# A change to a kernel

A Trainium2 kernel in raw Bass. Each change is traced through the code before it is run; then its result is given, and at the end why.

## The inputs

The reference program's inputs, by name, type and shape:

~~~text
x: float32 [8, 256, 128]
ctx_1024: float32 [8, 256, 128]
L0_attn_W_dkv: float32 [128, 32]
L0_attn_W_uk: float32 [32, 512]
L0_attn_W_uv: float32 [32, 512]
L0_attn_W_dq: float32 [128, 64]
L0_attn_W_uq: float32 [64, 512]
L0_attn_W_qr: float32 [64, 256]
L0_attn_W_kr: float32 [128, 32]
L0_attn_W_out: float32 [512, 128]
L0_attn_idx_wq: float32 [128, 256]
L0_attn_idx_wk: float32 [128, 64]
L0_attn_idx_w: float32 [4]
L0_attn_raw_delta: float32 [16]
L0_ffn_gate_w: float32 [8, 128]
L0_ffn_w1: float32 [8, 128, 512]
L0_ffn_b1: float32 [8, 512]
L0_ffn_w2: float32 [8, 512, 128]
L0_ffn_b2: float32 [8, 128]
~~~

## The kernel

This version passes the check below. Parts that the changes do not touch are left out, as marked.

~~~python
from contextlib import ExitStack
import numpy as np
import concourse.bass as bass
from concourse import mybir
from concourse.mybir import EngineType
ALU = mybir.AluOpType
ACT = mybir.ActivationFunctionType
F32 = mybir.dt.float32
BF16 = mybir.dt.bfloat16
U32 = mybir.dt.uint32
F32R = mybir.dt.float32r
I32 = mybir.dt.int32
AX = mybir.AxisListType.X
NB, L, DM = 8, 256, 128
# ... lines 15 to 17 left out
RH, RD = 16, 8
# ... lines 19 to 24 left out
SCALE = (DH + DR) ** -0.5
# ... lines 26 to 35 left out
GROUPS = tuple((b, most_tiles(b)) for b in ((0, 1), (2, 3), (4, 5)))
SORTED = sum(len(b) for b, _ in GROUPS)
DENSE = tuple(range(SORTED, NB))
UNITS = NE * len(DENSE)
GROUP_OF = [next(g for g, (b, _) in enumerate(GROUPS) if n in b) for n in range(SORTED)]
FIRST_TILE = [sum(n for _, n in GROUPS[:g]) for g in range(len(GROUPS) + 1)]
TILES = FIRST_TILE[-1]
LAST = len(GROUPS) - 1
NX, NW, NO, NG = 4, 4, 3, 2
W2_AT, B2_AT = FF + FF // 128, 2 * FF + FF // 128
WB = B2_AT + DM
MOST = 16
# ... lines 48 to 55 stand in the diff
    at, free = {}, [(step, s) for step in range(2, NB) for s in TILE_SLOTS] + [(NB, s) for s in END_SLOTS]
    for g, (batches, most) in enumerate(GROUPS):
        for k in range(-2, most + 1):
            here = next(p for p in free if p >= (batches[-1] + 2, FIRST_SLOT))
            free.remove(here)
            at[here] = (g, k)
    ends = {g: here for here, (g, k) in at.items()}
    gather, first, second, third = {}, {}, {}, {}
    for n in range(SORTED):
# ... lines 65 to 71 stand in the diff
TILE_AT, GATHER_AT, SUM_AT, MEAN_AT, NORM_AT = plan()
ALONE = min(k for (step, _), (g, k) in TILE_AT.items() if g == LAST and step == NB)
def constants():
    c = {}
    p = np.arange(128)
    c["ident"] = np.eye(128)
    c["key_no"] = np.stack([p, p % 64, 128 + p % 64], 1)
    def cut(t, n):
        s = np.arange(n)[None, :]
# ... lines 81 to 84 left out
    theta = 1.0 / 10000.0 ** (2.0 * np.arange(half) / DR)
    t = p[:, None] + 128 * np.arange(2)[None, :]
# ... lines 87 to 89 left out
    two = lambda a, b: np.stack([a, b], 3).reshape(128, -1)
# ... lines 91 to 93 left out
    rank = WIN + np.arange(FAR)
    ar = theta[np.arange(32) % half][:, None] * rank[None, :]
    sg = np.where(np.arange(32) < half, -1.0, 1.0)[:, None]
# ... lines 97 to 99 left out
    gam = 1.0 - np.exp(np.linspace(np.log(1 / 32.0), np.log(1 / 512.0), RH))
    base = (np.arange(0, RD, 2) + 0.4 * RD) / (1.4 * RD)
    inv = 1.0 / 10000.0 ** (np.arange(RD // 2) / (RD // 2))
    scale = base[None, None, :] ** (t[..., None] / 512.0)
# ... lines 104 to 107 left out
        return x.reshape(128, 2, 128)
    sign = np.tile([-1.0, 1.0], 64)
    for n, sc, d in (("q", scale, dec), ("k", 1 / scale, 1 / dec)):
        c["cos_" + n] = table(np.cos, sc, d).reshape(128, 256)
        c["sin_" + n] = (table(np.sin, sc, d) * sign).reshape(128, 256)
# ... lines 113 to 119 stand in the diff
        near = (r > 16 * par + q[:, None]) & (r <= 16 * par + 64 + q[:, None])
        far = np.arange(128)[None, :] // FAR == q[:, None] % 4
        c[f"hide{par}"] = np.where(np.concatenate([near, far], 1), 0, -1e30)
    c["expert_no"] = np.tile(np.arange(8.0), (128, 1))
    c["before"] = (p[:, None] < p[None, :]) * 1.0
    c["tile_row"] = np.tile(np.repeat(np.arange(MOST) * 1.0, NE), (128, 1))
    c["nothing"] = np.zeros((128, NE))
    for size in sorted({len(b) for b, _ in GROUPS}):
        c[f"row_start{size}"] = np.tile(np.arange(size * L // 128) * 128.0, (128, NE))
    return c
class Sig:
    def __init__(self, sem, per, lead=0):
        self.sem, self.per, self.lead = sem, per, lead
# ... lines 133 to 151 left out
class Inst:
    def __init__(self, n, par, half):
        self.n, self.par, self.half = n, par, half
        self.first, self.last = (isinstance(n, int) and n == k for k in (0, NB - 1))
# ... lines 156 to 160 left out
def build(nc, io, out):
    ctx = ExitStack()
    with ctx:
        sb = lambda name, shape, dt=F32: ctx.enter_context(nc.sbuf_tensor(name, shape, dt))
        pb = lambda name: ctx.enter_context(nc.psum_tensor(name, [128, 512], F32))
        def sig(name, per, lead=0):
            return Sig(ctx.enter_context(nc.semaphore(name)), per, lead)
        con = constants()
        cat, parts = {}, []
        at = 0
        for name, a in con.items():
            full = np.zeros((128, a.shape[1]), np.float32)
            full[:a.shape[0]] = a
            parts.append(full)
            cat[name] = (at, at + a.shape[1])
            at += a.shape[1]
        con_dram = nc.inline_tensor(np.concatenate(parts, 1), name="shape_constants").ap()
        xs_dram = [nc.dram_tensor(f"sorted_tokens{g}", [128 * n, DM], F32, kind="Internal").ap() for g, (_, n) in enumerate(GROUPS)]
        ys_dram = [nc.dram_tensor(f"expert_rows{g}", [128 * n, DM], F32, kind="Internal").ap() for g, (_, n) in enumerate(GROUPS)]
        slots_dram = nc.dram_tensor("far_slots", [2, (L - WIN) * FAR], BF16, kind="Internal").ap()
        cst = sb("cst", [128, at])
        C = lambda name, rows=128: cst[0:rows, cat[name][0]:cat[name][1]]
# ... lines 183 to 186 left out
        sm = sb("sm", [128, 4, 512])
        early_s = sm[:, :, :].rearrange("p a c -> p (a c)")
# ... lines 189 to 235 left out
        ots = sb("ots", [128, 2, L])
        xr, cn = sb("xr", [128, 2, 2, DM]), sb("cn", [128, 2, 2, DM])
        y, x1 = (sb(n, [128, 2, DM]) for n in ("y", "x1"))
        bst, mv = sb("bst", [128, 2, 6]), sb("mv", [128, 2, 2])
# ... lines 240 to 247 stand in the diff
        rT = sb("rT", [128, L])
        lg, ex, pr8 = (sb(n, [128, 2, NE]) for n in ("lg", "ex", "pr8"))
        mx2 = sb("mx2", [128, 3, 2])
        v8, i8, f8 = sb("v8", [128, NB, 2, 8]), sb("i8", [128, 2, 8], U32), sb("f8", [128, 2, 8])
        hm, hot = sb("hm", [128, 2, 2, 2, NE]), sb("hot", [128, 2, NE], BF16)
        before, ones = sb("before", [128, 128], BF16), sb("ones", [128, 128], BF16)
        taken, place = sb("taken", [128, NE]), sb("place", [128, 2, 2, NE])
        qq, qs, slot = sb("qq", [128, 4, NE]), sb("qs", [128, 4]), sb("slot", [128, NB, 4], U32)
        most = max(NE * len(b) * L // 128 for b, _ in GROUPS)
        flag, upto, row0 = sb("flag", [128, most]), sb("upto", [128, most]), sb("row0", [128, NE])
        past, owner = sb("past", [1, MOST, NE]), sb("owner", [1, MOST])
        lrow = sb("lrow", [1, len(GROUPS), MOST], I32)
# ... lines 260 to 272 left out
        bC = pb("bC")
# ... lines 274 to 311 left out
        c_freeA = sig("c_freeA", C_BY.count("A"), 1)
# ... lines 313 to 350 left out
        def program(stage_a, stage_b, stage_c, stage_d, tile_list, fetch, tile, collect, summed, means, normed, dense_first, dense_second, dense_end):
            listed = {GROUPS[g][0][-1] + 2: g for g in range(len(GROUPS))}
# ... lines 353 to 433 left out
        def _(sp):
# ... lines 435 to 442 left out
            load(d_delta, DELTA, (
                (dl[:, 0, 0:16], raw.broadcast_to([128, 16])),
                (dl[:, 0, 16:17], raw.rearrange("o (n k) -> o n k", k=1).broadcast_to([8, 16, 1])),
# ... lines 446 to 458 left out
            load(d_tables, TABLES, (
                (cst[:, at_[1]:], con_dram[:, at_[1]:]),
                (idxw[:, :], io["idx_w"].rearrange("(o n) -> o n", o=1).broadcast_to([128, NIH])),
            ))
            def stage_a(s, i):
# ... lines 464 to 474 left out
                if s == 17:
# ... lines 476 to 478 left out
                    sp.dma_start(sidx[:, :], row.rearrange("(o n) -> o n", o=1).broadcast_to([128, (L - WIN) * FAR])).then_inc(d_idx[i.par].sem, 16)
# ... lines 480 to 484 left out
            def stage_b(s, i):
# ... lines 486 to 495 left out
                if s == 3 and i.n == 1:
                    sp.wait_ge(s_zero.sem, 4)
                    for g, (_, n) in enumerate(GROUPS):
# ... lines 499 to 533 left out
            def fetch(g, k):
# ... lines 535 to 538 left out
                if k == 1:
                    sp.wait_ge(d_sent.sem, d_sent.at(GROUPS[g][0][-1], 64))
# ... lines 541 to 575 left out
        def _(pool):
# ... lines 577 to 680 left out
            def collect(n):
# ... lines 682 to 684 left out
                if n == GROUPS[g][0][0]:
                    done = FIRST_TILE[g] + GROUPS[g][1]
# ... lines 687 to 693 left out
            def tile_list(g):
                if g == 0:
                    pool.wait_ge(d_clear.sem, CLEARED)
                for n in GROUPS[g][0]:
# ... lines 698 to 709 left out
            def summed(n):
# ... lines 711 to 716 left out
                gates = v8[:, n, :, 0:2].rearrange("p t (r o) -> p r t o", o=1).broadcast_to([128, 2, 2, DM])
# ... lines 718 to 737 left out
        def _(pe):
            for s_ in (a_full, g_full, s_full, m_full, c_full, c_av, r_full):
                pe.sem_inc(s_.sem, s_.per * s_.lead)
            MM = nc.tensor.matmul
            ident = C("ident")
            def flip(dst, src, n, lo=0):
                return MM(dst, src, ident[lo:lo + n, lo:lo + n], is_transpose=True, start=True, stop=True)
            pe.wait_ge(d_weights.sem, WEIGHTS)
            for c in range(4):
                last = flip(bG[:, 64 * c:64 * c + 64], wuq[:, 128 * c:128 * c + 128], CQ)
            last.then_inc(w_full.sem, 1)
            for j, w in enumerate((wuk, wuv)):
                for c in range(4):
                    last = flip(bR[:, 32 * (4 * j + c):32 * (4 * j + c) + 32], w[:, 128 * c:128 * c + 128], CKV)
            last.then_inc(w_full.sem, 1)
            flip(bS[0:CQ, 0:128], wdq[:, :], 128)
            flip(bS[:, 128:136], gate[:, :], NE).then_inc(w_full.sem, 1)
            def absorb():
                pe.wait_ge(w_free.sem, 3)
                for h in range(NH):
                    lo = 64 * (h % 2)
                    last = MM((bM, bC)[h % 2][0:CQ, 32 * (h // 2):32 * (h // 2) + 32], wuqT[lo:lo + 64, h // 2, :], wukvT[lo:lo + 64, h // 2, :],
                              start=True, stop=True)
                last.then_inc(w_full.sem, 1)
            def query_weights():
                pe.wait_ge(d_out_weights.sem, OUT_WEIGHTS)
                pe.wait_ge(w_free.sem, 4)
                MM(bG[:, 0:256], wdqT[:, :], absq[:, :], start=True, stop=True)
                MM(bG[:, 256:512], wdqT[:, :], wqr[:, :], start=True, stop=True).then_inc(w_full.sem, 1)
            def out_weights():
                for j in range(2):
                    for h in range(j, NH, 2):
                        lo, r = 64 * j, 32 * (h % 4)
                        last = MM((bC, bH)[j][r:r + CKV, 128 * (h // 4):128 * (h // 4) + 128], wukvT[lo:lo + 64, 4 + h // 2, :],
# ... lines 772 to 774 left out
            def fill(products):
                for _ in range(products):
                    MM(bG[:, :], ident, wide, start=True, stop=True)
            held = {}
            def emptied_r():
# ... lines 780 to 785 left out
                if "flip" in held:
                    pe.wait_ge(t_xt.sem, t_xt.at(held["flip"], 1))
# ... lines 788 to 790 left out
            def stage_a(s, i):
# ... lines 792 to 799 left out
                if s == 0:
                    w = bank(0)
                    pe.wait_ge(d_x[p].sem, d_x[p].at(i.half, 16))
                    for t in range(2):
                        last = flip(w[:, 128 * t:128 * t + 128], xn[:, p, t, :], 128)
                    full(last)
                    if i.first:
                        absorb()
                if s == 1:
                    w = bank(1)
                    if i.first:
                        pe.wait_ge(d_late.sem, LATE)
                    pe.wait_ge(a_free.sem, a_free.at(i.n, 1))
                    for c in range(2):
                        last = MM(w[:, 192 * c:192 * c + 192], iwq[:, 128 * c:128 * c + 128], xT[:, 64:256],
                                  start=True, stop=True)
                    full(last)
                if s == 1.5:
                    w = bank(2)
                    full(MM(w[:, 0:192], iwk[:, :], xT[:, 0:192], start=True, stop=True))
                    if i.first:
                        query_weights()
                if s == 3:
                    pe.wait_ge(a_free.sem, a_free.at(i.n, 3))
                    both = bank(3), bank(4)
                    for c in range(2):
                        for r in range(2):
                            lo = 64 * r
                            last = MM(both[r][:, 128 * c:128 * c + 128], qiT[lo:lo + 64, c, 0:128], kiT[lo:lo + 64, 0:128],
# ... lines 829 to 831 left out
                if s == 4.5:
                    both = bank(5), bank(6)
                    for c in range(2):
                        for r in range(2):
                            lo = 64 * r
                            last = MM(both[r][0:64, 192 * c:192 * c + 192], qiT[lo:lo + 64, c, 128:192], kiT[lo:lo + 64, :],
# ... lines 838 to 840 left out
                if s in (5, 5.5):
                    if i.first:
                        pe.wait_ge(w_free.sem, 5)
                    for t in [int(2 * s) - 10]:
                        w = bank(7 + t)
                        full(MM(w[:, :], xT[:, 128 * t:128 * t + 128], wq_all[:, :], start=True, stop=True))
                if s == 6:
                    w = bank(9)
                    for t in range(2):
                        last = MM(w[:, 64 * t:64 * t + 64], xT[:, 128 * t:128 * t + 128], wkv[:, :], start=True, stop=True)
                    full(last)
                    if i.first:
                        out_weights()
                if s == 9:
                    w = bank(10)
                    pe.wait_ge(g_kv.sem, g_kv.at(i.n, 1))
                    for t in range(2):
                        last = flip(w[:, 128 * t:128 * t + 128], kdn[:, t, :], 128)
                    full(last)
                if s in (12, 12.5, 14, 14.5):
                    t = (int(s) - 12) // 2
                    pe.wait_ge(g_q.sem, g_q.at(i.n, t + 1))
                    for hg in [int(2 * s) % 2]:
                        w = bank(11 + 2 * t + hg)
                        for h in range(4):
                            last = flip(w[:, 128 * h:128 * h + 128], qn[:, t, 4 * hg + h, :], 128)
                        full(last)
            def gather(i, tile):
# ... lines 869 to 882 left out
                for n, (table, kt) in enumerate(products):
                    last = MM(w[0:96, :], table, oh[:, pair % 2, kt, SLOTS * (tile % 2):SLOTS * (tile % 2) + SLOTS],
                              start=(n == 0), stop=(n == len(products) - 1))
                last.then_inc(g_full.sem, 1)
            def scores(i, tile):
# ... lines 888 to 894 left out
                if tile < T0:
                    MM(bS[:, o:o + 96], q, kd[:, p, 0:96], start=True, stop=True).then_inc(s_full.sem, 1)
                    return
                k0 = 32 * ((tile - T0) // 2)
                MM(bS[:, o:o + 96], q, kd[:, p, k0:k0 + 96], start=True, stop=True, skip_group_check=True)
                pe.wait_ge(g_out.sem, g_out.at(i.n, g + 1))
                for c in range(4):
                    last = MM(bS[32 * c:32 * c + 32, o + 96:o + SW], qall[0:96, p, 128 * tile + 32 * c:128 * tile + 32 * c + 32],
                              gs[:, g % 2, 128 * c:128 * c + 128], start=True, stop=True, skip_group_check=True)
                last.then_inc(s_full.sem, 1)
            def far_latents(i, tile):
                g = tile - T0
                pe.wait_ge(d_lat[g % 2].sem, d_lat[g % 2].at(i.n, 16 * (g // 2 + 1)))
                flip(bM[:, LATENT:LATENT + 128], vstk[:, g % 2, :], 128)
            def turn(i, tile):
                pe.wait_ge(s_nrm.sem, s_nrm.at(i.n, tile + 1))
                w = ppn[:, tile % 2, :]
                if tile < T0:
                    return flip(bM[0:96, 0:128], w[:, 0:96], 128)
                flip(bM[:, 0:128], w[:, 0:128], 128)
                return flip(bM[:, 128:256], w[:, 96:SW], 128)
            def weigh(i, tile):
                g, p = tile - T0, i.par
                near = ckw[:, p, 0 if g < 0 else g // 2, :]
                for j in range(4):
                    last = MM(bM[32 * j:32 * j + 32, WEIGHED:WEIGHED + 32], near,
                              pts[0:96, 0:128].rearrange("p (q a b) -> p b a q", a=2, b=4)[:, j, :, :],
                              start=True, stop=True, skip_group_check=True)
                for c in range(4) if g >= 0 else ():
                    for j in range(4):
                        last = MM(bM[32 * j:32 * j + 32, WEIGHED:WEIGHED + 32].rearrange("p (a q) -> p a q", a=2)[:, :, 4 * c:4 * c + 4],
                                  vgs[:, 32 * c:32 * c + 32],
                                  pts[:, 128 + 32 * c:160 + 32 * c].rearrange("p (q a b) -> p b a q", a=2, b=4)[:, j, :, :],
                                  start=False, stop=True, skip_group_check=True)
                return last
            def stage_b(s, i):
                if s < 0:
                    return
# ... lines 933 to 946 stand in the diff
                s = int(s)
                if 1 <= s <= NT + 1:
                    pe.wait_ge(m_out.sem, m_out.at(i.n, s - 1))
                    pe.sem_inc(s_pass.sem, 1)
# ... lines 951 to 959 left out
            def stage_c(s, i):
# ... lines 961 to 965 left out
                def bank(use):
                    u = C_AT[use]
                    emptied(C_USES[u - 1][0], i.n if u >= 1 else i.n - 1)
                    return bC
                full = lambda ins: ins.then_inc(c_full.sem, 1)
                if s == 0:
                    w = bank("out")
                    pe.wait_ge(m_out.sem, m_out.at(i.n, 17))
                    for t in range(2):
                        for h in range(2):
                            last = MM(w[:, 128 * t:128 * t + 128], ots[:, h, 128 * t:128 * t + 128], wvo[:, h, :],
                                      start=(h == 0), stop=(h == 1))
                    full(last)
                if s in (-2, -1.5):
                    t = int(2 * s + 4)
                    if i.first and t == 0:
                        pe.wait_ge(w_free.sem, 7)
# ... lines 983 to 989 stand in the diff
                    full(MM(w[:, 0:128], rkn[:, 0, :], cn[:, p, 0, :], start=True, stop=True))
                if s == 4:
                    w = bank("query_dims")
                    pe.wait_ge(r_q.sem, r_q.at(i.n, 1))
                    full(flip(w[:, 0:128], rqn[:, 1, :], 128))
                if s in (9, 14):
# ... lines 996 to 999 left out
                    o = 256 + 128 * t
                    if t == 1:
                        MM(bR[:, o:o + 128], st[:, :], qT[:, :], start=True, stop=True, skip_group_check=True)
                    held["retained"] = (i.n, t + 1)
                    for v in range(4):
                        for g in range(4):
                            last = MM(bR[32 * g:32 * g + 32, o:o + 128], cnm[:, t, v, 32 * g:32 * g + 32],
                                      sm[:, g, 128 * v:128 * v + 128], start=(t == 0 and v == 0), stop=True,
                                      skip_group_check=True)
                    last.then_inc(c_av.sem, 1)
                if s in (4.5, 9):
                    t = s // 9
# ... lines 1012 to 1024 stand in the diff
                    for t in range(2):
                        last = flip(w[:, 128 * t:128 * t + 128], rT[:, 128 * t:128 * t + 128], 128)
                    full(last)
                if s == 17:
                    w = bank("tokens")
                    pe.wait_ge(c_x2.sem, c_x2.at(i.n, 1))
                    for t in range(2):
                        last = flip(w[:, 128 * t:128 * t + 128], x2[:, i.n, t, :], 128)
                    full(last)
            def stage_d(s, i):
                if s == 0:
                    pe.wait_ge(c_freeA.sem, c_freeA.at(i.n, C_BY.count("A")))
                    emptied_r()
                    for t in range(2):
                        last = MM(bR[:, 8 * t:8 * t + 8], x2T[:, i.par, 128 * t:128 * t + 128], gateT[:, :], start=True, stop=True)
# ... lines 1040 to 1043 left out
                elif s == 2:
                    pe.wait_ge(r_m.sem, r_m.at(i.n, 1))
                    emptied_r()
                    MM(bR[:, 24:32], before[:, :], hot[:, 1, :], start=True, stop=False, skip_group_check=True)
                    MM(bR[:, 24:32], ones[:, :], hot[:, 0, :], start=False, stop=True, skip_group_check=True)
                    MM(bR[:, 16:24], before[:, :], hot[:, 0, :], start=True, stop=True, skip_group_check=True)
                    MM(bR[:, 32:40], ones[:, :], hot[:, 0, :], start=True, stop=False, skip_group_check=True)
                    MM(bR[:, 32:40], ones[:, :], hot[:, 1, :], start=False, stop=True, skip_group_check=True).then_inc(r_full.sem, 1)
# ... lines 1052 to 1054 left out
            def turn_rows(g, k):
# ... lines 1056 to 1059 left out
                else:
                    if k < 2:
                        emptied_r()
                    held["flip"] = t
                flip(flip_bank(g, k), xs[:, t % NX, :], 128).then_inc(t_flip.sem, 1)
            def first(g, k):
# ... lines 1066 to 1071 left out
                for f in range(4):
                    last = MM(w[:, 128 * f:128 * f + 128], wt[:, t % NW, 128 * f:128 * f + 128], xt[:, t % 2, :],
                              start=True, stop=True)
                last.then_inc(t_first.sem, 1)
            def second(g, k):
# ... lines 1077 to 1084 left out
                for f in range(4):
                    last = MM(w[:, 0:128], ht[:, t % 2, f, :], wt[:, t % NW, W2_AT + 128 * f:W2_AT + 128 * f + 128],
# ... lines 1087 to 1090 left out
            def tile(g, k, q):
                n = GROUPS[g][1]
                if not alone(g, k):
# ... lines 1094 to 1097 left out
                    if q == 1 and 0 <= k + 1 < n:
                        first(g, k + 1)
                else:
                    if q == 0 and 0 <= k + 1 < n:
                        first(g, k + 1)
# ... lines 1103 to 1106 left out
            def dense_first(v):
                t = TILES + v
                pe.wait_ge(d_wt[t % NW].sem, d_wt[t % NW].at(t // NW, 16))
                for half in range(2):
# ... lines 1111 to 1115 left out
                    for f in range(2):
                        lo = 256 * half + 128 * f
                        last = MM(w[:, 256 * f:256 * f + 256], wt[:, t % NW, lo:lo + 128], x2T[:, DENSE[v // NE] % 2, :],
                                  start=True, stop=True)
                    last.then_inc(e_first.sem, 1)
            def dense_second(v):
# ... lines 1122 to 1127 left out
                for r in range(2):
                    for f in range(4):
                        last = MM(bW[v % 2][:, 128 * r:128 * r + 128], hs[:, v % 2, f, 128 * r:128 * r + 128],
# ... lines 1131 to 1144 left out
        def _(act):
            for s_ in (a_free, a_soft, own_aa, s_exp, s_nrm, m_out, c_freeA, c_ret, ln_rs, own_ac, r_ex, own_ad, f_rs):
                act.sem_inc(s_.sem, s_.per * s_.lead)
            AC = nc.scalar.activation
            copy = nc.scalar.copy
            act.wait_ge(d_delta.sem, DELTA)
            AC(dl[:, 1, :], dl[:, 0, :], ACT.Exp, scale=-1.0).then_inc(s_sin.sem, 1)
            act.wait_ge(s_dl.sem, 1)
            AC(dl[:, 4, :], dl[:, 2, :], ACT.Sin).then_inc(s_sin.sem, 1)
            AC(dl[:, 5, :], dl[:, 3, :], ACT.Sin).then_inc(s_sin.sem, 1)
            nc.scalar.preload_act_table_set("natural_log_exp_and_others")
            def empty(k, pairs):
                act.wait_ge(w_full.sem, k)
                for dst, src in pairs:
                    last = copy(dst, src)
# ... lines 1160 to 1163 left out
            def absorbed():
                act.wait_ge(w_full.sem, 4)
                heads = absq[:, :].rearrange("q (c j n) -> q j c n", j=2, n=CKV)
                for j in range(2):
                    last = AC(heads[:, j, :, :], (bM, bC)[j][0:CQ, 0:128].rearrange("q (c n) -> q c n", c=4), ACT.Copy,
                              scale=SCALE)
# ... lines 1170 to 1172 left out
            def stage_a(s, i):
                p = i.par
                full = lambda u: act.wait_ge(a_full.sem, a_full.at(i.n, u + 1))
                free = lambda ins: ins.then_inc(a_free.sem, 1)
                ring = lambda u: bW[(u + p) % 2]
                oa.batch(s, i.n)
                if s == 0:
                    full(0)
                    free(copy(xT[:, :], ring(0)[:, 0:256]))
                    if i.first:
                        absorbed()
                if s == 1:
                    full(1)
                    free(copy(qiT[:, :, :], ring(1)[:, 0:384].rearrange("p (c n) -> p c n", c=2)))
                if s == 1.5:
                    full(2)
                    free(copy(kiT[:, :], ring(2)[:, 0:192]))
                    if i.first:
                        empty(5, [(wq_all[:, :], bG[:, :])])
                if s == 3:
                    for r in range(2):
# ... lines 1194 to 1196 left out
                        free(AC(ra[:, r::2, :], ring(3 + r)[:, 0:256].rearrange("p (c n) -> p c n", c=2), ACT.Relu))
                if s == 4.5:
                    for r in range(2):
                        full(5 + r)
                        free(AC(rb[:, r::2, :], ring(5 + r)[0:64, 0:384].rearrange("p (c n) -> p c n", c=2), ACT.Relu))
                if s in (5, 5.5):
                    for t in [int(2 * s) - 10]:
# ... lines 1204 to 1207 left out
                        copy(qn[:, t, :, 0:32], w[:, 0:256].rearrange("p (h c) -> p h c", c=32))
                        k = oa.did(AC(pa[:, t, :], w[:, 256:512], ACT.Abs))
                        free(AC(pr[:, t, :], w[:, 256:512], ACT.Relu))
                        oa.wait(k)
                        k = oa.did(AC(pa[:, t, :], pa[:, t, :], ACT.Exp, scale=-1.0))
                        oa.wait(k)
                        AC(pa[:, t, :], pa[:, t, :], ACT.Ln, bias=1.0).then_inc(a_soft.sem, 1)
                if s == 6:
# ... lines 1216 to 1219 left out
                    if not i.first:
                        act.wait_ge(d_ck.sem, d_ck.at(i.n - 1, 16 * len(WINDOWS)))
                    copy(ktab[:, :, 0:32], kv[:, :, 0:32])
                    k = oa.did(AC(ka[:, :, :], kv[:, :, 32:64], ACT.Abs))
                    free(AC(kr[:, :, :], kv[:, :, 32:64], ACT.Relu))
                    oa.wait(k)
                    k = oa.did(AC(ka[:, :, :], ka[:, :, :], ACT.Exp, scale=-1.0))
                    oa.wait(k)
                    AC(ka[:, :, :], ka[:, :, :], ACT.Ln, bias=1.0).then_inc(a_soft.sem, 1)
                if s == 7 and i.first:
                    for j in range(2):
                        rows = [slice(r, r + CKV) for r in (32 * j, 64 + 32 * j)]
                        empty(6 + j, [(wvo[r, :, :], (bC, bH)[j][r, 0:256].rearrange("p (c n) -> p c n", c=2)) for r in rows])
                if s == 9:
                    full(10)
                    copy(kd[:, p, :], ring(10)[:, 0:256]).then_inc(a_free.sem, 1)
                if s in (12, 12.5, 14, 14.5):
                    t = (int(s) - 12) // 2
                    for hg in [int(2 * s) % 2]:
# ... lines 1239 to 1241 left out
                        free(copy(dst, ring(u)[:, :].rearrange("p (h t) -> p h t", h=4)))
            def stage_b(s, i):
# ... lines 1244 to 1246 left out
                if s == int(s):
                    if s < NT:
# ... lines 1249 to 1251 left out
                        AC(pp[:, s % 2, 0:w], bS[:, 0:w] if s < T0 else pp[:, s % 2, :], ACT.Exp, scale=1.0 if s < T0 else -1.0,
                           bias=nmx[:, s % 2:s % 2 + 1], accum_out=lsum[:, s % 2:s % 2 + 1]).then_inc(s_exp.sem, 1)
                    return
                if s == int(s) + 0.75 and s < NT:
# ... lines 1256 to 1258 left out
                    AC(ppn[:, t % 2, 0:w], pp[:, t % 2, 0:w], ACT.Copy, scale=rls[:, t % 2:t % 2 + 1]).then_inc(s_nrm.sem, 1)
# ... lines 1260 to 1262 left out
                if 1 <= s <= NT + 1:
                    act.wait_ge(m_full.sem, m_full.at(i.n, s))
                    if s <= T0:
                        last = copy(pts[0:96, 0:128], bM[0:96, 0:128])
                    elif s <= NT:
                        last = copy(pts[:, :], bM[:, 0:256])
                    if T0 < s <= NT:
                        last = copy(vgs[:, :].rearrange("p (c l) -> p c l", c=4),
                                    bM[:, LATENT:LATENT + 128].rearrange("p (l c) -> p c l", c=4))
                    if 2 <= s:
# ... lines 1273 to 1275 left out
                        last = copy(ots[:, :, TQ * t:TQ * t + TQ], bM[:, WEIGHED:WEIGHED + 32].rearrange("p (a q) -> p a q", a=2))
                    last.then_inc(m_out.sem, 1)
            def rsqrt_start(i, k):
                act.wait_ge(ln_st.sem, ln_st.at(i.n, k))
                m = oc.did(AC(lnv[:, 1, :], lnv[:, 0, :], ACT.Ln))
                oc.wait(m)
                AC(lnv[:, 2, :], lnv[:, 1, :], ACT.Exp, scale=-0.5).then_inc(ln_rs.sem, 1)
            def stage_c(s, i):
                full = lambda use: act.wait_ge(c_full.sem, c_full.at(i.n, C_AT[use] + 1))
                free = lambda ins: ins.then_inc(c_freeA.sem, 1)
# ... lines 1286 to 1288 left out
                if s in (-2, -1.5):
                    t = int(2 * s + 4)
                    full(f"keys{t}")
                    free(copy(kS[:, t, :, :], bC[:, :].rearrange("p (g c) -> p g c", g=4)))
                if s == 4:
                    full("query_dims")
                    free(copy(qT[:, :], bC[:, 0:128]))
                if s in (9, 14):
                    t = s // 14
                    act.wait_ge(c_av.sem, c_av.at(i.n, t + 1))
                    act.wait_ge(c_full.sem, c_full.at(i.n - 1, C_AT["retained"] + 1))
# ... lines 1300 to 1309 stand in the diff
                    full("tokens")
                    act.wait_ge(r_full.sem, r_full.at(i.n - 1, 1))
                    free(copy(x2T[:, i.par, :], bC[:, 0:256]))
            od = Own(act, own_ad)
            def stage_d(s, i):
                if s == 0:
                    act.wait_ge(r_lg.sem, r_lg.at(i.n, 1))
                    AC(ex[:, :, :], lg[:, :, :], ACT.Exp).then_inc(r_ex.sem, 1)
# ... lines 1318 to 1321 left out
            def tile(g, k, q):
                if q == (0 if alone(g, k) else 1) and 0 <= k + 1 < GROUPS[g][1]:
# ... lines 1324 to 1328 left out
                    for f in range(4):
                        last = AC(ht[:, t % 2, f, :], w[:, 128 * f:128 * f + 128], ACT.Relu,
# ... lines 1331 to 1336 left out
            def means(n):
                act.wait_ge(f_st.sem, f_st.at(n, 1))
                od.batch(-1, n)
                od.wait(od.did(AC(fln[:, 1, :], fln[:, 0, :], ACT.Ln)))
                AC(fln[:, 2, :], fln[:, 1, :], ACT.Exp, scale=-0.5).then_inc(f_rs.sem, 1)
            def normed(n):
                pass
            def dense_first(v):
# ... lines 1345 to 1347 left out
                for half in range(2):
                    act.wait_ge(e_first.sem, e_first.at(v, half + 1))
                    w = (bH, bG)[half]
                    for f in range(2):
                        b = FF + 2 * half + f
                        last = AC(hs[:, v % 2, 2 * half + f, :], w[:, 256 * f:256 * f + 256], ACT.Relu, bias=wt[:, t % NW, b:b + 1])
# ... lines 1354 to 1361 left out
        def _(dve):
# ... lines 1363 to 1382 left out
            cd, sd = (dl[:, k:k + 1, 0:16].broadcast_to([128, 12, 16]) for k in (0, 1))
# ... lines 1384 to 1386 left out
            link(TT(rc, wide(C("cos2")), cd, ALU.mult))
            link(TT(rt, wide(C("sin2")), sd, ALU.mult))
            link(TT(rc, rc, rt, ALU.subtract))
            link(TT(rs, wide(C("ssin2")), cd, ALU.mult))
            link(TT(rt, wide(C("scos2")), sd, ALU.mult))
# ... lines 1392 to 1394 left out
            def ranks():
                for lo in (32, 64):
                    r = slice(lo, lo + 32)
                    link(TS(rank_u[r, :], C("rank_a")[r, :], dl[r, 0, 16:17], None, ALU.mult))
                    last = STT(rank_t[r, :], C("rank_b")[r, :], dl[r, 1, 16:17], rank_u[r, :], ALU.mult, ALU.add)
# ... lines 1400 to 1402 left out
                nc.vector.tensor_copy(before[:, :], C("before"))
                dve.wait_ge(s_rot.sem, 2)
                assert prep.k == s_prep.per, prep.k
            def second_half():
# ... lines 1407 to 1413 left out
                for kind in range(2):
                    if kind == 1:
                        oq.wait(oq.k)
                    c4 = hv(rot_c[:, kind, 1, :]).broadcast_to([128, NH, 2, 16])
                    s4 = hv(rot_s[:, kind, 1, :]).broadcast_to([128, NH, 2, 16])
# ... lines 1419 to 1427 left out
            def top_keys(i):
                dve.wait_ge(g_kv.sem, g_kv.at(i.n, 1))
                dve.wait_ge(g_spl.sem, g_spl.at(i.n - 1, 5))
                TT(ktop[:, :].bitcast(U32), ktab[:, :, :].rearrange("p t c -> p (t c)").bitcast(U32), high[:, 0:1].broadcast_to([128, 192]),
                   ALU.bitwise_and).then_inc(g_top.sem, 1)
            ov, oc = Own(dve, own_va), Own(dve, own_vc)
# ... lines 1434 to 1440 stand in the diff
                dve.wait_ge(done.sem, first)
                TT(rest, x, top, ALU.subtract).then_inc(done.sem, 1)
            def weighted(raw, dst, cut, n):
                k = ov.did(TS(dst, raw[:, 0, :], idxw[0:n, 0:1], None, ALU.mult))
# ... lines 1445 to 1464 left out
            def stage_a(s, i):
                ov.batch(s, i.n)
                if s == 4:
                    dve.wait_ge(a_free.sem, a_free.at(i.n, 5))
                    weighted(ra, sa[:, :], C("cut_a"), 128)
                if s == 5:
                    dve.wait_ge(a_free.sem, a_free.at(i.n, 7))
                    weighted(rb, sbb[:, :], C("cut_b", 64), 64)
                if s == 9 and not i.first:
# ... lines 1474 to 1480 left out
                if s == 12:
# ... lines 1482 to 1486 left out
                    if i.first:
# ... lines 1488 to 1490 left out
            def stage_b(s, i):
# ... lines 1492 to 1494 left out
                if s in (1.25, 3.25, 5.25, 7.25, 9.25, 11.25):
# ... lines 1496 to 1502 left out
                    last = TS(oh[:, c % 2, 0, :], src, C("key_no")[:, keys:keys + 1], None, ALU.is_equal)
                    if c >= 4:
                        last = TS(oh[:, c % 2, 1, :], src, C("key_no")[:, 2:3], None, ALU.is_equal)
# ... lines 1506 to 1513 left out
                if s < NT:
# ... lines 1515 to 1518 left out
                    else:
                        dve.wait_ge(s_nrm.sem, s_nrm.at(i.n, s - 1))
                        nc.vector.tensor_tensor_reduce(pp[:, s % 2, :], bS[:, 0:SW], C(f"hide{s % 2}"), -1.0, 3e38, ALU.add, ALU.min,
                                                       accum_out=nmx[:, s % 2:s % 2 + 1]).then_inc(s_max.sem, 1)
                if T0 <= s + 1 < NT:
# ... lines 1524 to 1527 left out
                    TT(gs[:, g % 2, :].rearrange("p (t j) -> p t j", j=FAR),
                       bG[0:96, :].rearrange("p (t j) -> p t j", j=FAR),
                       rank_t[:, :].rearrange("p (o j) -> p o j", o=1).broadcast_to([96, TQ, FAR]),
# ... lines 1531 to 1549 left out
            def stage_c(s, i):
                p = i.par
                full = lambda use: dve.wait_ge(c_full.sem, c_full.at(i.n, C_AT[use] + 1))
                free = lambda ins: ins.then_inc(c_freeV.sem, 1)
                freed = lambda use: dve.wait_ge(c_freeV.sem, c_freeV.at(i.n, C_BY[:C_AT[use] + 1].count("V")))
                two = lambda ap: ap.rearrange("p (t c) -> p t c", t=2)
                oc.batch(-1 if s < FIRST_C else 0, i.n)
# ... lines 1557 to 1563 stand in the diff
                    dve.wait_ge(d_cx[p].sem, d_cx[p].at(i.half, 32))
                    free(TT(y[:, :, :], two(bC[:, 0:256]), xr[:, p, :, :], ALU.add))
                    freed("out")
                    moments(oc, y, bst, mv, lnv, ln_st)
# ... lines 1568 to 1574 stand in the diff
                    normalise(oc, i, 1, x1, y, mv, lnv, c_x1)
                if s == -1:
                    full("state")
                    free(TT(st[:, :], bC[:, 0:128], C("carry"), ALU.mult))
                if s in SCORES_AT:
# ... lines 1580 to 1582 left out
                    free(TT(sm[:, u % 4, :].rearrange("p (v c) -> p v c", v=4), bC[:, :].rearrange("p (v c) -> p v c", v=4),
                            C("causal").rearrange("p (o c) -> p o c", o=1).broadcast_to([128, 4, 128]), ALU.mult))
                if s == 14.5:
                    full("retained")
                    dve.wait_ge(c_x1.sem, c_x1.at(i.n, 1))
                    free(TT(y[:, :, :], two(bC[:, 0:256]), x1[:, :, :], ALU.add))
# ... lines 1589 to 1594 left out
            def over_experts(r):
                return mx2[:, r, :].rearrange("p (t o) -> p t o", o=1).broadcast_to([128, 2, NE])
            def router(i):
# ... lines 1598 to 1619 left out
                for r in range(2):
                    k = od.did(TT(hm[:, i.par, r, :, :], C("expert_no").rearrange("p (o e) -> p o e", o=1).broadcast_to([128, 2, NE]),
                                  f8[:, :, r:r + 1].broadcast_to([128, 2, NE]), ALU.is_equal))
# ... lines 1623 to 1625 left out
            def gates(i, k):
                for r in range(2):
                    k = oe.did(TT(hm[:, i.par, r, :, :], C("expert_no").rearrange("p (o e) -> p o e", o=1).broadcast_to([128, 2, NE]),
                                  f8[:, :, r:r + 1].broadcast_to([128, 2, NE]), ALU.is_equal))
# ... lines 1630 to 1637 left out
            def stage_d(s, i):
# ... lines 1639 to 1647 left out
                if s == 3 and i.n not in DENSE:
                    dve.wait_ge(r_full.sem, r_full.at(i.n, 2))
                    since = C("nothing") if i.n == GROUPS[GROUP_OF[i.n]][0][0] else taken[:, :]
                    k = od.did(TT(place[:, p, :, :], bR[:, 16:32].rearrange("p (t e) -> p t e", t=2),
                                  since.rearrange("p (o e) -> p o e", o=1).broadcast_to([128, 2, NE]), ALU.add))
# ... lines 1653 to 1655 left out
            def tile_list(g):
                ol.batch(-1, g)
                batches = GROUPS[g][0]
# ... lines 1659 to 1661 left out
                k = ol.did(TT(each(flag[:, 0:n]), taken[:, :].rearrange("p (e o) -> p e o", o=1).broadcast_to([128, NE, n // NE]),
                              each(C(f"row_start{len(batches)}")), ALU.is_gt))
# ... lines 1664 to 1669 left out
                for b in batches:
                    os_.batch(-1, b)
                    base = row0[:, :].rearrange("p (o e) -> p o e", o=1).broadcast_to([128, 2, NE])
                    k = os_.did(TT(place[:, b % 2, :, :], place[:, b % 2, :, :], base, ALU.add))
                    os_.wait(k)
                    k = os_.did(TT(qq[:, :, :].rearrange("p (r t) e -> p r (t e)", r=2),
                                   hm[:, b % 2, :, :, :].rearrange("p r t e -> p r (t e)"),
                                   place[:, b % 2, :, :].rearrange("p (o t) e -> p o (t e)", o=1).broadcast_to([128, 2, 2 * NE]), ALU.mult))
# ... lines 1678 to 1683 left out
                k = ol.did(TT(past[:, :, :], ends_row.broadcast_to([1, MOST, NE]),
                              C("tile_row", 1).rearrange("p (t e) -> p t e", e=NE), ALU.is_le))
# ... lines 1686 to 1691 left out
            def tile(g, k, q):
                n = GROUPS[g][1]
# ... lines 1694 to 1752 left out
CLEARED = 16 * sum((n + 3) // 4 for _, n in GROUPS)
# ... lines 1754 to 1756 left out
def kernel(**inputs):
# ... lines 1758 to 1767 left out
    packed = np.ascontiguousarray(np.concatenate([
        w1, b1.reshape(NE, 4, 128).transpose(0, 2, 1),
        w2.reshape(NE, 4, 128, DM).transpose(0, 2, 1, 3).reshape(NE, 128, 4 * DM),
        np.broadcast_to(b2[:, None, :], (NE, 128, DM))], axis=2))
# ... lines 1772 to 1777 left out
~~~

## The check

Each version is built for the chip and then run in the instruction-level simulator with its race detector on. The run must end, and the outputs must be finite and agree with the reference within bounds. A version can fail by a data race, a semaphore race, a deadlock, NaN or inf, wrong values, a read of memory that it has not written, or a refusal by the build. The simulator fills memory that was never written with NaN and refuses most reads of bytes that still belong to an earlier tile. The race detector takes semaphore waits and drains, with what follows from them, as order. Queue order serves between TensorE's matmuls and transposes, except in the row-tile case below; on another engine it does not order a compute instruction's write after an earlier compute instruction's read, whatever the distance. It also counts as data races, when nothing orders them, two engines on one PSUM bank and 32-partition quadrant, reads included; two matmuls from different row tiles of one tiling mode into one bank and quadrant; and two Pool instructions in which different Q7 cores both read or both write the same 16 partitions, the cores being counted from each operand's start partition. A wait on an engine's compute instruction covers its earlier compute instructions. Most reads of SBUF or PSUM bytes last written under another tensor's name are refused, padding included.

## Change 1, to the kernel above

~~~diff
--- before.py
+++ after.py
@@ -48,8 +48,9 @@
 TILE_SLOTS = (0, 2, 4, 5, 8, 10, 13, 15, 17)
 LIST_SLOT, FIRST_SLOT = 2, 6
 FILLED = ((2,), (1, 2))
+FILLS_FIRST, FILLS = 1, 2
 FETCH_SLOTS = (4, 5, 6)
-SUM_LATE, MEAN_LATE, NORM_LATE = 4, 7, 9
+SUM_LATE, MEAN_LATE, NORM_LATE = 3, 6, 7
 END_SLOTS = (0, 1, 2, 3, 4, 5, 6, 7, 8, 9, 9.5, 10, 11)
 DENSE_SLOTS = (11.5, 12, 13, 14, 15, 16, 17, 18, 19)
 def plan():
@@ -65,7 +66,7 @@
         g = GROUP_OF[n]
         if g < LAST:
             step, s = ends[g]
-            s += 2 + 3 * (n - GROUPS[g][0][0])
+            s += 2 + 2 * (n - GROUPS[g][0][0])
             for table, late in ((gather, 0), (first, SUM_LATE), (second, MEAN_LATE), (third, NORM_LATE)):
                 table[step + (s + late) // NS, (s + late) % NS] = n
     return at, gather, first, second, third
@@ -113,7 +114,6 @@
     c["causal"] = (p[None, :] >= p[:, None]) * 1.0
     hd = p // RD
     c["carry"] = (hd[:, None] == hd[None, :]) * (gam[hd] ** 128)[:, None]
-    c["variant"] = ((p[:, None] % 32) // RD == np.arange(4)[None, :]) * 1.0
     q = p // NH
     for par in range(2):
         r = np.arange(96)[None, :]
@@ -240,8 +240,8 @@
         lnv = sb("lnv", [128, 6, 2])
         rqn = sb("rqn", [128, 2, DM])
         r1, r2, rkn = (sb(n, [128, 2, DM]) for n in ("r1", "r2", "rkn"))
-        rks, rqs = sb("rks", [128, 2, 4, 4, 32]), sb("rqs", [128, 2, 4, 4, 32])
-        kS, qV = sb("kS", [128, 2, 4, 128], F32R), sb("qV", [128, 4, 4, 128], F32R)
+        rks, rqs = sb("rks", [128, 2, 4, 4, 4, RD]), sb("rqs", [128, 2, 4, 4, 4, RD])
+        kS, qV = sb("kS", [128, 2, 4, 128], F32R), sb("qV", [128, 4, 128], F32R)
         qT = sb("qT", [128, 128])
         st = sb("st", [128, 128])
         cnm = sb("cnm", [128, 2, 4, DM])
@@ -933,14 +933,14 @@
                 if s == 0:
                     pe.wait_ge(a_free.sem, a_free.at(i.n, 15))
                 if s == int(s):
-                    if s in FILLED[i.n <= GROUPS[0][0][-1] + 1]:
-                        fill(2)
+                    if s in FILLED[0 < i.n <= GROUPS[0][0][-1] + 1]:
+                        fill(FILLS_FIRST if i.first else FILLS)
                     if s < NT:
                         scores(i, s)
                     if T0 <= s + 1 < NT:
                         gather(i, s + 1)
                     if s == 0:
-                        fill(2)
+                        fill(FILLS_FIRST if i.first else FILLS)
                     return
                 if s > int(s) + 0.25:
                     return
@@ -983,7 +983,7 @@
                     w = bank(f"keys{t}")
                     pe.wait_ge(r_ks.sem, r_ks.at(i.n, 2))
                     for g in range(4):
-                        last = flip(w[:, 128 * g:128 * g + 128], rks[:, t, g, :, :].rearrange("p a d -> p (a d)"), 128)
+                        last = flip(w[:, 128 * g:128 * g + 128], rks[:, t, g, :, :, :].rearrange("p v a e -> p (v a e)"), 128)
                     full(last)
                 if s == -1:
                     w = bank("state")
@@ -1012,13 +1012,17 @@
                     w = bank(f"queries{int(t)}")
                     pe.wait_ge(r_qs.sem, r_qs.at(i.n, 2))
                     for g in range(4):
-                        last = flip(w[:, 128 * g:128 * g + 128], rqs[:, int(t), g, :, :].rearrange("p a d -> p (a d)"), 128)
+                        last = flip(w[:, 128 * g:128 * g + 128], rqs[:, int(t), g, :, :, :].rearrange("p v a e -> p (v a e)"), 128)
                     full(last)
                 if s in SCORES_AT:
                     u = SCORES_AT.index(s)
                     t, g = u // 4, u % 4
                     w = bank(f"scores{u}")
-                    full(MM(w[:, :], kS[:, t, g, :], qV[:, g, :, :], start=True, stop=True))
+                    for v in range(4):
+                        r = slice(32 * v, 32 * v + 32)
+                        last = MM(w[:, 128 * v:128 * v + 128], kS[r, t, g, :], qV[r, g, :], start=True, stop=True,
+                                  skip_group_check=True, tile_position=(32 * v, 0))
+                    full(last)
                 if s == 14.5:
                     w = bank("retained")
                     pe.wait_ge(c_ret.sem, c_ret.at(i.n, 2))
@@ -1300,10 +1304,7 @@
                     copy(rT[:, 128 * t:128 * t + 128], bR[:, 256 + 128 * t:384 + 128 * t]).then_inc(c_ret.sem, 1)
                 if s in (4.5, 9):
                     full("queries0" if s == 4.5 else "queries1")
-                    for v in range(4):
-                        last = AC(qV[:, :, v, :], bC[:, :].rearrange("p (g c) -> p g c", g=4), ACT.Copy,
-                                  scale=C("variant")[:, v:v + 1])
-                    free(last)
+                    free(copy(qV[:, :, :], bC[:, :].rearrange("p (g c) -> p g c", g=4)))
                 if s == 15:
                     rsqrt_start(i, 2)
                 if s == 17:
@@ -1434,7 +1435,7 @@
             def settled():
                 dve.sem_inc(s_pass.sem, 1)
             flat = lambda ap: ap.rearrange("p t c -> p (t c)")
-            twice = lambda x: x[:, :, :].rearrange("p t (g o d) -> p (t g) o d", g=4, o=1).broadcast_to([128, 8, 2, 32])
+            twice = lambda x: x[:, :, :].rearrange("p t (g o e) -> p (t g) o e", g=RH, o=1).broadcast_to([128, 2 * RH, 2, RD])
             def split(top, rest, x, done, first):
                 mask = high[:, 0:1].rearrange("p (a b c) -> p a b c", a=1, b=1) if len(x.shape) == 4 else high[:, 0:1]
                 TT(top.bitcast(U32), x.bitcast(U32), mask.broadcast_to(list(x.shape)), ALU.bitwise_and).then_inc(done.sem, 1)
@@ -1557,7 +1558,7 @@
                 if s == -2.5:
                     dve.wait_ge(r_k.sem, r_k.at(i.n, 1))
                     dve.wait_ge(c_full.sem, c_full.at(i.n - 1, C_AT["keys1"] + 1))
-                    parts = rks[:, :, :, :, :].rearrange("p t g (a b) d -> p (t g) a b d", a=2)
+                    parts = rks[:, :, :, :, :, :].rearrange("p t g v (a b) e -> p (t g v) a b e", a=2)
                     split(parts[:, :, 0, :, :], parts[:, :, 1, :, :], twice(rkn), r_ks, r_ks.at(i.n, 1))
                 if s == 0:
                     full("out")
@@ -1568,7 +1569,7 @@
                 if s == 3:
                     dve.wait_ge(r_q.sem, r_q.at(i.n, 1))
                     dve.wait_ge(c_full.sem, c_full.at(i.n - 1, C_AT["queries1"] + 1))
-                    parts = rqs[:, :, :, :, :].rearrange("p t g (b a) d -> p (t g) a b d", a=2)
+                    parts = rqs[:, :, :, :, :, :].rearrange("p t g v (b a) e -> p (t g v) a b e", a=2)
                     split(parts[:, :, 0, :, :], parts[:, :, 1, :, :], twice(rqn), r_qs, r_qs.at(i.n, 1))
                 if s == 1:
                     dve.wait_ge(ln_rs.sem, ln_rs.at(i.n, 1))
~~~

### Trace

1. The hunks in order.
- Constants: `FILLS_FIRST, FILLS = 1, 2` are new. `SUM_LATE, MEAN_LATE, NORM_LATE` go from 4, 7, 9 to 3, 6, 7.
- `plan()`: the step between batches of a group goes from 3 slots to 2.
- `constants()`: the 4-column table `variant` is removed.
- Buffers: `rks` and `rqs` go from [128,2,4,4,32] to [128,2,4,4,4,RD]. `qV` goes from [128,4,4,128] to [128,4,128].
- PE `stage_b`: the `FILLED` index and the number of fills into `bG` change.
- PE `stage_c`: both flips use the new shape. The score product becomes four matmuls with `tile_position=(32 * v, 0)` into the `scores{u}` bank.
- ACT `stage_c`: four scaled copies become one `copy` into `qV`.
- DVE: `twice` and the two `parts` views are recut to RD columns.

2. Late slots. With s the end slot of a group and a pair of batches, gather falls at s+2 and s+4, summed at s+5 and s+7, means at s+8 and s+10, normed at s+9 and s+11. Before, they were s+2/5, s+6/9, s+9/12 and s+11/14. Each batch keeps the order gather, summed, means, normed. Does `summed(n+1)` overwrite something `means(n)` still needs? It stood in the same slot as `means(n)` before and now stands one slot earlier. The DVE and Pool bodies are left out, so this remains unresolved and carries no verdict. On ACT, `means(n)` waits `f_st.at(n, 1)`, and batches still rise in order.

3. Removal of `variant`. The only printed reader is the removed `scale=C("variant")[:, v:v + 1]`. `cat` and `at` are rebuilt from the dictionary, so later tables shift together with their slices. Nothing printed names it afterwards.

4. Sizes. `rks` per partition is 2*4*4*4*8 = 1024 elements, against 2*4*4*32 = 1024 before. `qV` falls from 2048 to 512 elements. SBUF use falls, so space is no issue.

5. Fills. `FILLED[0 < i.n <= GROUPS[0][0][-1] + 1]` is `FILLED[0 < n <= 2]`, a bool index: n=0 takes (2,), n=1 and 2 take (1, 2), n=3 takes (2,). For n=0 one product is issued, otherwise two. `fill` increments no semaphore and its products go to `bG`. At s=0 the fill follows `scores` as before. At s=1, batch 0 loses a fill, which removes writes only. No semaphore count moves.

6. DVE split. `twice(rkn)`: [128,2,128] with g=16, o=1 gives e=8, hence [128,32,1,8], broadcast to [128,32,2,8]. The `rks` view `p t g v (a b) e -> p (t g v) a b e` with a=2 gives [128,32,2,2,8]. `parts[:, :, 0, :, :]` is [128,32,2,8], the same shape. Group strides are uniform: v steps 32, g 128, t 512, so (t g v) merges. `len(x.shape) == 4` still holds, so `mask` gets its 4-D form. Three free dims were used before too. Slots in `rks` become top, top, rest, rest; in `rqs`, cut `(b a)`, they become top, rest, top, rest. Contracting all four slots gives (top+rest)*(top+rest), so the values are complete.

7. Flips. `rks[:, t, g]` as `(v a e)` has 4*4*8 = 128 columns. After the transpose, partition 32v + 8a + e holds variant v, so `kS[32v:32v+32, t, g, :]` is head 4g+v. `twice` numbers heads g*4+v from 16 slices of 8 columns, which agrees. `qV[32v:32v+32, g, :]` is the same head. The former masked product over 128 rows kept partitions with (p % 32)//8 = v; the new rows select the same head directly. Values agree.

8. ACT copy. Destination `qV[:, :, :]` and source `bC` viewed as [128,4,128] match. One `free` is issued as before, so `c_freeA` is unchanged. The writer of `qV` is this copy, under that name, over all 512 columns.

9. Score matmuls, u=0: t=0, g=0. `w = bank("scores0")` passes `emptied(...)` and returns `bC`. Then four instructions follow:
- v=0: rows 0:32, row tile 0, output `bC[:, 0:128]`.
- v=1: rows 32:64, row tile 32, output `bC[:, 128:256]`.
- v=2: rows 64:96, row tile 64, output `bC[:, 256:384]`.
- v=3: rows 96:128, row tile 96, output `bC[:, 384:512]`.

K is 32 and M is 128, so each output covers partitions 0 to 127, which is all four quadrants. `pb` makes `bC` [128, 512] F32, 2048 bytes, exactly one bank. All four therefore write one bank in the same quadrants, from four row tiles of one tiling mode.

10. Does anything order those four? The loop body holds only `MM`. There is no `wait_ge` between trips, and the sole increment, `full(last)`, follows the loop. Does queue order close it? TensorE matmuls start and complete in program order, but the Trainium skill's PSUM page says different row tiles cannot access one bank at the same time, that software must synchronise them, and that two such writes raise the collision error. The tensor engine page puts the starts of such tiles about 4 ns apart, so the 128-column streams overlap. The check excludes row tiles from queue order in the same way. Disjoint columns do not help, because the collision goes by bank and quadrant.

11. Contrast with neighbours. `absorb` sends `lo = 64 * (h % 2)` to `(bM, bC)[h % 2]`; `stage_a` at 3 and 4.5 sends row half r to `both[r]`; `out_weights` uses `(bC, bH)[j]`. Those keep the row halves in separate banks, while the new loop uses a single `w`.

12. `start=True` on all four. Each clears the has_written bits of the whole bank, but no group accumulates and each column range is written once, so the data is not disturbed by that. The operands are F32R with 128 moving columns at 32-aligned partitions, matching the stated position. The Trainium skill states nothing that refuses this form, so a refusal by the build has no support here.

13. Middle and last trips: u=4 is t=1, g=0; u=7 is t=1, g=3. Only `kS` and `qV` indices change; `bC` is the target every time. The pattern repeats for each score bank of every batch.

14. Ranking. The certain fault is the unordered row-tile pair v=0, v=1 in `bC` at the first `scores0` of batch 0. The late-slot shift is only an open question and would matter later, from the end of group 0. Semaphore totals on `c_full`, `c_freeA` and `c_freeV` keep their counts, so no deadlock shows, and the arithmetic is right. The forecast is a PSUM bank conflict reported as a data race.

Verdict before the run: it fails with a data race (chance of passing: 4 in 100).

### Result

The version failed with a data race.

~~~text
PsumBankConflict: PSUM bank conflict (core 0): PE WRITE(bC) and the earlier PE WRITE(bC) both use PSUM bank 5, partitions 0-31, and nothing orders them: the earlier instruction is PE instruction #547 and engine PE is only synchronized with PE instructions through #536. PSUM collision: two Tensor Engine matmuls from different row tiles (stationary operands at SBUF partitions 0 and 32, tiling mode 32x128) write the same PSUM bank quadrant (partitions 0-127 and 0-127) without ordering. The PE array runs different row tiles of one tiling mode concurrently; on trn2 this is NRT error 1004 (PSUM_COLLISION) at 4 or more fp32 columns per matmul and silently wrong sums at 1-2 columns.
Prior Instruction I-3095 :  PE Matmult wait:S[c_freeA]>=10 out=[dt.float32@bC_set:[[512, 128], [1, 128]]] in=[dt.float32r@qV_set:[[512, 32], [1, 128]], dt.float32r@kS_set:[[1024, 32], [1, 128]]] start_tensor_calc=True stop_tensor_calc=True tile_size=(32, 128) tile_position=(0, 0) 
Current Instruction I-3096 :  PE Matmult out=[dt.float32@bC_set+128:[[512, 128], [1, 128]]] in=[dt.float32r@qV_set+16384:[[512, 32], [1, 128]], dt.float32r@kS_set+32768:[[1024, 32], [1, 128]]] start_tensor_calc=True stop_tensor_calc=True tile_size=(32, 128) tile_position=(32, 0) 
  F
~~~

## Trying a fix

Steps 9 and 10 found it. I-3095, row tile 0, and I-3096, row tile 32, both write bC, bank 5; PE #547 is unordered, with synchronization only through #536. Each later tile must wait for the preceding matmul's completion, which needs a semaphore of its own.

~~~diff
--- before.py
+++ after.py
@@ -311,4 +311,5 @@
         c_full = sig("c_full", len(C_USES), 2)
         c_freeA = sig("c_freeA", C_BY.count("A"), 1)
+        c_row = sig("c_row", 24)
         c_freeV = sig("c_freeV", C_BY.count("V"), 1)
         r_ks, r_qs = sig("r_ks", 2, 1), sig("r_qs", 2, 1)
@@ -1021,4 +1022,7 @@
                     for v in range(4):
                         r = slice(32 * v, 32 * v + 32)
+                        if v:
+                            last.then_inc(c_row.sem, 1)
+                            pe.wait_ge(c_row.sem, c_row.at(i.n, 3 * u + v))
                         last = MM(w[:, 128 * v:128 * v + 128], kS[r, t, g, :], qV[r, g, :], start=True, stop=True,
                                   skip_group_check=True, tile_position=(32 * v, 0))
~~~

Each matmul after v=0 waits for its predecessor's completion, so all four row tiles are ordered. Eight score products with three increments each give 24 per batch; the waits ask for 3 * u + v, ending at 24. The final matmul still increments c_full once. No buffer grows. One semaphore is added, likely within the supply. The larger risk is the moved SUM_LATE, MEAN_LATE and NORM_LATE slots, whose DVE and Pool bodies are left out. Chance of passing: 77 in 100.

The patched version passed the check.

The pass confirms that the added order was what the check lacked. Three increments per bank use and the waits on `c_row` link all four tiles, so this cures the fault; the patched version was not run on a chip. It gives up the overlap of the row tiles. "Each later tile must wait" and "needs a semaphore of its own" are too strong: a bank per row tile, as `absorb` has for its row halves, or a drain between the matmuls would also do. The guess about semaphore supply held.

## Why change 1 failed

The deciding rule is on the Trainium skill's PSUM page: matmuls from different row tiles of one tiling mode may not write one PSUM bank and quadrant without synchronisation, disjoint columns included. Before the change, one matmul over all 128 rows wrote each score bank, so there was no second row tile.

The fault is one that a chip would meet: that page gives error 1004 at four or more fp32 columns, and these writes have 128. The failing version was not run on a chip.

The trace in hindsight. The trace's forecast of a data race was right, and steps 9 and 10 decided it. The recounts in steps 4 and 5 hold. The message confirms u=0; batch 0 is likely, since no batch is named. Step 2's doubt about `summed` and `means` rested on left-out bodies. The patched version keeps those slots, the `(v a e)` layout and the copy into `qV`, and the check accepts them together; they were not run on a chip.

To carry over. Wherever matmuls use different row tiles of one tiling mode, for example after one full-height matmul is split, check that different row tiles never write one PSUM bank and quadrant without a semaphore wait or a drain between them. Disjoint columns and TensorE queue order do not protect them.
